# Token-scale prologue (split image load and abs-max) and the loading of the stacked query/key parts

A Trainium2 kernel in raw Bass, reviewed for correctness before it was run.

## The reference

~~~python
import numpy as np
import jax
import jax.numpy as jnp
def _softmax(x, axis=-1):
    return jax.nn.softmax(x, axis=axis)
def _gelu(x):
    return jax.nn.gelu(x, approximate=True)
def _silu(x):
    return jax.nn.silu(x)
def _sigmoid(x):
    return jax.nn.sigmoid(x)
def _layernorm(x, axis=-1, eps=1e-05):
    m = jnp.mean(x, axis=axis, keepdims=True)
    v = jnp.var(x, axis=axis, keepdims=True)
    return (x - m) / jnp.sqrt(v + eps)
def _scatter_add(tgt, idx, src, axis=0):
    return tgt.at[idx].add(src)
def _segment_sum(src, seg, n):
    return jax.ops.segment_sum(src, seg, n)
kernel_name = 'mk_vit_tower_d1_tok_img768_r4_5db87c'
def setup_inputs(seed: int=0):
    np.random.seed(seed)
    _w = jnp.asarray
    def _rec_inputs():
        import jax
        import jax.numpy as jnp
        _rk = jax.random.key(seed)
        x = 7.57192e-06 + 1.00007 * jax.random.normal(jax.random.fold_in(_rk, 1), (4, 3, 112, 112), jnp.float32)
        return x
    x = _rec_inputs()
    def _L0_tok_setup():
        import jax, jax.numpy as jnp
        import numpy as np
        QMAX = 127.0
        def fake_quant(v):
            s = jnp.maximum(jnp.max(jnp.abs(v)), 1e-08) / QMAX
            return jnp.round(jnp.clip(v / s, -QMAX, QMAX)) * s
        key = jax.random.key(seed)
        k1, k2, k3 = jax.random.split(key, 3)
        B, C, H, W = (64, 3, 224, 224)
        D, P = (192, 8)
        x = jax.random.normal(k1, (B, C, H, W), dtype=jnp.float32)
        w = jax.random.normal(k2, (D, C, P, P), dtype=jnp.float32) * 0.02
        b = jax.random.normal(k3, (D,), dtype=jnp.float32) * 0.02
        return {'x': x, 'w': w, 'b': b}
    _L0_tok_all = _L0_tok_setup()
    _L0_tok_in = {k: v for k, v in _L0_tok_all.items() if k in ('w', 'b')}
    del _L0_tok_all
    def _L0_attn_setup():
        import jax, jax.numpy as jnp
        import numpy as np
        B, N, E, H = (8, 256, 192, 12)
        HD = E // H
        key = jax.random.key(seed)
        k1, k2, k3, k4, k5 = jax.random.split(key, 5)
        s = 0.02
        return {'query': jax.random.normal(k1, (B, N, E), dtype=jnp.float32), 'qkv_w': jax.random.normal(k2, (3 * E, E), dtype=jnp.float32) * s, 'qkv_b': jax.random.normal(k3, (3 * E,), dtype=jnp.float32) * s, 'out_w': jax.random.normal(k4, (E, E), dtype=jnp.float32) * s, 'out_b': jax.random.normal(k5, (E,), dtype=jnp.float32) * s}
    _L0_attn_all = _L0_attn_setup()
    _L0_attn_in = {k: v for k, v in _L0_attn_all.items() if k in ('qkv_w', 'qkv_b', 'out_w', 'out_b')}
    del _L0_attn_all
    def _L0_ffn_setup():
        import jax, jax.numpy as jnp
        import numpy as np
        D_MODEL = 192
        N_EXPERTS = 16
        TOP_K = 2
        D_FF = 4 * D_MODEL
        B, L = (4, 512)
        key = jax.random.key(seed)
        ks = jax.random.split(key, 6)
        s_in = 1.0 / np.sqrt(D_MODEL)
        s_ff = 1.0 / np.sqrt(D_FF)
        x = jax.random.normal(ks[0], (B, L, D_MODEL), dtype=jnp.float32)
        Wr = jax.random.uniform(ks[1], (N_EXPERTS, D_MODEL), jnp.float32, -s_in, s_in)
        W1 = jax.random.uniform(ks[2], (N_EXPERTS, D_MODEL, D_FF), jnp.float32, -s_in, s_in)
        b1 = jax.random.uniform(ks[3], (N_EXPERTS, D_FF), jnp.float32, -s_in, s_in)
        W2 = jax.random.uniform(ks[4], (N_EXPERTS, D_FF, D_MODEL), jnp.float32, -s_ff, s_ff)
        b2 = jax.random.uniform(ks[5], (N_EXPERTS, D_MODEL), jnp.float32, -s_ff, s_ff)
        return {'x': x, 'Wr': Wr, 'W1': W1, 'b1': b1, 'W2': W2, 'b2': b2}
    _L0_ffn_all = _L0_ffn_setup()
    _L0_ffn_in = {k: v for k, v in _L0_ffn_all.items() if k in ('Wr', 'W1', 'b1', 'W2', 'b2')}
    del _L0_ffn_all
    return {'x': x, 'L0_tok_w': _L0_tok_in['w'], 'L0_tok_b': _L0_tok_in['b'], 'L0_attn_qkv_w': _L0_attn_in['qkv_w'], 'L0_attn_qkv_b': _L0_attn_in['qkv_b'], 'L0_attn_out_w': _L0_attn_in['out_w'], 'L0_attn_out_b': _L0_attn_in['out_b'], 'L0_ffn_Wr': _L0_ffn_in['Wr'], 'L0_ffn_W1': _L0_ffn_in['W1'], 'L0_ffn_b1': _L0_ffn_in['b1'], 'L0_ffn_W2': _L0_ffn_in['W2'], 'L0_ffn_b2': _L0_ffn_in['b2']}
def reference(x, L0_tok_w, L0_tok_b, L0_attn_qkv_w, L0_attn_qkv_b, L0_attn_out_w, L0_attn_out_b, L0_ffn_Wr, L0_ffn_W1, L0_ffn_b1, L0_ffn_W2, L0_ffn_b2):
    import jax
    import jax.numpy as jnp
    def _L0_tok_ref(x, w, b):
        import jax, jax.numpy as jnp
        import numpy as np
        QMAX = 127.0
        def fake_quant(v):
            s = jnp.maximum(jnp.max(jnp.abs(v)), 1e-08) / QMAX
            return jnp.round(jnp.clip(v / s, -QMAX, QMAX)) * s
        B, C, H, W = x.shape
        D, _, P, _ = w.shape
        gh, gw = (H // P, W // P)
        xq = fake_quant(x)
        wq = fake_quant(w)
        xp = xq.reshape(B, C, gh, P, gw, P)
        out = jnp.einsum('bchpwq,dchq->bhwd', xp.transpose(0, 1, 2, 3, 4, 5), wq, optimize=True) if False else jnp.einsum('bcxpyq,dcpq->bxyd', xp, wq)
        out = out + b
        out = out.reshape(B, gh * gw, D)
        return out
    def _L0_attn_ref(query, qkv_w, qkv_b, out_w, out_b):
        import jax, jax.numpy as jnp
        import numpy as np
        B, N, E, H = (8, 256, 192, 12)
        HD = E // H
        b, n, e = query.shape
        scale = HD ** (-0.5)
        qkv = query @ qkv_w.T + qkv_b
        qkv = qkv.reshape(b, n, 3, H, HD)
        q = qkv[:, :, 0].transpose(0, 2, 1, 3)
        k = qkv[:, :, 1].transpose(0, 2, 1, 3)
        v = qkv[:, :, 2].transpose(0, 2, 1, 3)
        attn = jnp.einsum('bhqd,bhkd->bhqk', q, k) * scale
        attn = jax.nn.softmax(attn, axis=-1)
        x = jnp.einsum('bhqk,bhkd->bhqd', attn, v)
        x = x.transpose(0, 2, 1, 3).reshape(b, n, e)
        return x @ out_w.T + out_b
    def _L0_ffn_ref(x, Wr, W1, b1, W2, b2):
        import jax, jax.numpy as jnp
        import numpy as np
        D_MODEL = 192
        N_EXPERTS = 16
        TOP_K = 2
        D_FF = 4 * D_MODEL
        B, L = (4, 512)
        logits = jnp.einsum('bld,ed->ble', x, Wr)
        probs = jax.nn.softmax(logits, axis=-1)
        top_p, top_idx = jax.lax.top_k(probs, TOP_K)
        gating = jnp.sum(jax.nn.one_hot(top_idx, N_EXPERTS, dtype=probs.dtype) * top_p[..., None], axis=-2)
        gate_e = jnp.moveaxis(gating, -1, 0)
        def step(y, params):
            W1e, b1e, W2e, b2e, ge = params
            h = jax.nn.gelu(jnp.einsum('bld,df->blf', x, W1e) + b1e, approximate=False)
            out = jnp.einsum('blf,fd->bld', h, W2e) + b2e
            return (y + ge[..., None] * out, None)
        y0 = jnp.zeros_like(x)
        y, _ = jax.lax.scan(step, y0, (W1, b1, W2, b2, gate_e))
        return x + y
    h = _L0_tok_ref(x, L0_tok_w, L0_tok_b)
    h = h + _L0_attn_ref(_layernorm(h, axis=-1), L0_attn_qkv_w, L0_attn_qkv_b, L0_attn_out_w, L0_attn_out_b)
    h = h + _L0_ffn_ref(_layernorm(h, axis=-1), L0_ffn_Wr, L0_ffn_W1, L0_ffn_b1, L0_ffn_W2, L0_ffn_b2)
    return h
_drawn_inputs = setup_inputs
def setup_inputs(seed=0):
    import zlib
    import numpy as np
    out = dict(_drawn_inputs(seed))
    spreads = {}
    factors = {'L0_attn_qkv_b': 2.925, 'L0_ffn_b1': 25.421, 'L0_ffn_b2': 8.0}
    for name, (base, spread) in spreads.items():
        noise = np.random.default_rng([zlib.crc32(name.encode()), seed]).standard_normal(out[name].shape)
        drawn = base * np.exp(spread * noise) if base else spread * noise
        out[name] = jnp.asarray(drawn.astype(out[name].dtype))
    for name, factor in factors.items():
        out[name] = (out[name] * factor).astype(out[name].dtype)
    return out
~~~

## The kernel before

This version passed the check below.

Parts that the change does not touch are left out, as marked.

~~~python
from contextlib import ExitStack
import concourse.bass as bass
from concourse import mybir
F32 = mybir.dt.float32
BF16 = mybir.dt.bfloat16
U32 = mybir.dt.uint32
I32 = mybir.dt.int32
ALU = mybir.AluOpType
ACT = mybir.ActivationFunctionType
AX = mybir.AxisListType.X
P = 128
IMG = 4
TP = 98
NQ = 2 * TP
NT = 2 * IMG
TOK = NT * TP
D = 192
KC = 96
H, HD = 12, 16
PARTS = 3
STACK = (((0, 1, 2), (3, 4), (5,)), ((0, 3, 5), (1, 4), (2,)))
TILES = 3
XW, YW = 2 * NQ, NQ
LOW = 32
NE, FF = 16, 768
FC = FF // P
CAP = P
NOV = 12
ROW = D + 2
RING = 8
EOG = 4
LAST = NE - 1
W2R = FC * D + FC
HALF = P // 2
PAIRS = FC // 2
W1R = PAIRS * 3 * P
XS_LOADS = ((0, 4), (4, 10), (10, 16))
GATHERED, EARLY = 3, 2
GATHER_BANKS = (4, 6, 7)
COUNTS_BANK = 5
AWAKE = {("A1", 0): 2, ("A3", 1): 4, ("S2", 1): 6,
         ("N", 0): 3, ("N", 1): 3, ("N", 2): 3, ("N", 3): 3,
         ("D1", 3): 1, ("D2", 3): 1, ("D3", 3): 9, ("E1", 3): 1}
AWAKE_TOKENS = 6
AWAKE_GATHER = 2
WARM_SCALES = 2
GROUP = 4
PROBS = 2 * GROUP
MAGIC = 12582912.0
BIG = 65536.0
LARGE = 1e30
EPS = 1e-5
BANKS = (5, 6, 7)
FILL_HEAD, FILL_TAIL = 4, 0
C_ID, C_MAGIC, C_EXPERT, C_E128, C_THR, C_TRI16, C_OVC, C_I12, C_LT = 0, 128, 140, 156, 172, 178, 434, 450, 462
C_PICK = C_LT + TP
C_N = C_PICK + H
# ... lines 58 to 88 left out
def vit_block(nc, xp, wtok, tokb, wqkv, wout, wr, w1, w2, b2, consts, out):
    order = schedule()
    piece, free_from, users = {}, {bank: 0 for bank in BANKS}, {bank: 0 for bank in BANKS}
    for at, (kind, b, _) in enumerate(order):
        if kind in ("B", "C", "L", "G", "Q", "S1", "S2", "R"):
            continue
        for i in range(2 if kind in ("A2", "D1") else 1):
            bank = min(BANKS, key=lambda x: free_from[x])
            if (kind, b) == ("E3", IMG - 1):
                bank = COUNTS_BANK
            assert free_from[bank] <= at + 1
            piece[kind, b, i] = bank, users[bank], len(piece)
            users[bank] += 1
            free_from[bank] = (order.index(("S2", b, 0)) if kind == "A2" else at) + 1
    with ExitStack() as ctx:
        def sb(name, shape, dt=F32):
            return ctx.enter_context(nc.sbuf_tensor(name, shape, dt))
        def sem(name):
            return ctx.enter_context(nc.semaphore(name))
        ps = ctx.enter_context(nc.psum_tensor("ps", [P, 8, 512], F32))
        halves_out = nc.dram_tensor("halves_out", (2 * TOK + (EOG + 1) * CAP, D), F32, kind="Internal").ap()
        slots = nc.dram_tensor("slots", ((NE + NOV) * CAP, ROW), F32, kind="Internal").ap()
        parts_out = nc.dram_tensor("parts_out", (IMG, PARTS, 2 * D, NQ), BF16, kind="Internal").ap()
        con = sb("con", [P, C_N])
        x_sb = sb("x_sb", [TP, 2 * TOK])
        warm = sb("warm", [P, 2])
        xq = sb("xq", [KC, 2, TOK], BF16)
        wt_sb = sb("wt_sb", [KC, 2 * D])
        wtq = sb("wtq", [KC, 2, D], BF16)
        amax = sb("amax", [KC, 2])
        qs = sb("qs", [2, 4])
        sc = sb("sc", [P, 5])
        ones = sb("ones", [P, P])
        onesb = sb("onesb", [TP, TP], BF16)
        ltb = sb("ltb", [TP, TP], BF16)
        wqkv_sb = sb("wqkv_sb", [P, 2, 3 * D])
        wo_sb = sb("wo_sb", [P, 2, D])
        wr_sb = sb("wr_sb", [P, 2, NE])
        minus = sb("minus", [P, P], BF16)
        rowb = sb("rowb", [TP, D])
        h = sb("h", [TP, NT, D])
        stats = sb("stats", [TP, NT, 6])
        mv = sb("mv", [TP, NT, 2])
        rstd = sb("rstd", [TP, NT])
        var = sb("var", [TP, NT])
        power = sb("power", [TP, NT])
        xn1 = sb("xn1", [TP, NT, D])
        xnT = sb("xnT", [P, 2, NQ])
        token_room = sb("token_room", [P, TOK])
        pick_room = sb("pick_room", [P, TOK + 2])
        parts = sb("parts", [P, PARTS, TILES * NQ], BF16)
        room = sb("room", [P, 3 * H * NQ])
# ... lines 141 to 147 left out
        probs = [half.rearrange("p (b k n) -> p b k n", b=GROUP, k=2)
                 for half in (x_sb[:, 0:GROUP * 2 * NQ], prob_more[:, :])]
        oT = sb("oT", [P, 2, 3, NQ])
        rec = sb("rec", [TP, 2, H])
# ... lines 152 to 182 left out
        xsT = view(9 * CAP).rearrange("p (b k n) -> p b k n", b=3, k=3)
        extra_hT = (parts[:, :, :].rearrange("p q n -> p (q n)")[:, 0:2 * FC * CAP].bitcast(F32)
                    .rearrange("p (m n) -> p m n", m=FC))
        xe = view(GATHERED * D).rearrange("p (e d) -> p e d", e=GATHERED)
        eo = view(2 * D).rearrange("p (b d) -> p b d", b=2)
        eog = view((EOG + 1) * D).rearrange("p (b d) -> p b d", b=EOG + 1)
        token_no = token_room[:, :]
        slot_int, slot_no = token_room[0:TP, 0:CAP].bitcast(I32), token_room[0:TP, CAP:2 * CAP]
        at_slot = prob_more[:, 0:(IMG - EARLY) * 2 * GATHERED * CAP].rearrange("p (t n) -> p t n",
                                                                               t=(IMG - EARLY) * 2)
        one_hot, last_id = pick_room[:, 0:TOK], pick_room[:, TOK:TOK + 2]
        split_in = [x_sb[:, 0:NT * D].rearrange("p (t d) -> p t d", t=NT), h]
        extra_cmp = view(NE * NE)[0:TP, :]
        extra_e = view(3 * NE)[0:TP, :].rearrange("p (i e) -> p i e", i=3)
        extra_val = view(2 * NT * NE)[0:TP, :].rearrange("p (i t e) -> p i t e", i=2, t=NT)
        extra_sel = view(2 * NT * NE)[0:TP, :].rearrange("p (k t e) -> p k t e", k=2, t=NT)
        extra_slotf = view(2 * NT)[0:TP, :].rearrange("p (k t) -> p k t", k=2)
        extra_slot = view(2 * NT)[0:TP, :].bitcast(U32).rearrange("p (k t) -> p k t", k=2)
        extra_idf = view(NOV + 1)[0:1, :]
        extra_id = view(NOV + 1)[0:1, :].bitcast(I32)
        ident = con[:, C_ID:C_ID + P]
        con_in, x_in, wt_in, small_in, row_in, pad_in = (sem(n) for n in
            ("con_in", "x_in", "wt_in", "small_in", "row_in", "pad_in"))
        ring_in = [sem(f"ring_in{i}") for i in range(RING)]
        scales_ready, clipped, weights_quantised = sem("scales_ready"), sem("clipped"), sem("weights_quantised")
        dve_link, pool_link = sem("dve_link"), sem("pool_link")
        pool_set = sem("pool_set")
        padded = sem("padded")
        amax_ready, amax_turned, scale_diag, scale_spread, quantised = (sem(n) for n in
            ("amax_ready", "amax_turned", "scale_diag", "scale_spread", "quantised"))
        tok_done, h_ready, xn1_ready = sem("tok_done"), sem("h_ready"), sem("xn1_ready")
        misc_ready = sem("misc_ready")
        bank_read = {bank: sem(f"bank_read{bank}") for bank in BANKS}
        var_ready, rstd_ready = sem("var_ready"), sem("rstd_ready")
        part_ready, rest_ready, stack_in = sem("part_ready"), sem("rest_ready"), sem("stack_in")
        part_stored = [sem(f"part_stored{p}") for p in range(PARTS)]
        vaug_ready, minus_ready, ltb_ready, copied = (sem(n) for n in ("vaug_ready", "minus_ready", "ltb_ready", "copied"))
        mxp_ready, pick_ready, rows_zeroed = sem("mxp_ready"), sem("pick_ready"), sem("rows_zeroed")
        s_done, mx_ready = sem("s_done"), sem("mx_ready")
        st_done, exp_done, pv_done, oT_ready = (sem(n) for n in ("st_done", "exp_done", "pv_done", "oT_ready"))
        xn2_ready, lexp_ready, mask_ready, slot_ready, base_ready, rows_ready = (sem(n) for n in
            ("xn2_ready", "lexp_ready", "mask_ready", "slot_ready", "base_ready", "rows_ready"))
        halves_zeroed, scattered = sem("halves_zeroed"), sem("scattered")
        xs_in = [sem(f"xs_in{i}") for i in range(len(XS_LOADS))]
        t_done, xsT_ready, w1_done, gelu_done, w2_done, eo_ready, eog_ready = (sem(n) for n in
            ("t_done", "xsT_ready", "w1_done", "gelu_done", "w2_done", "eo_ready", "eog_ready"))
# ... lines 229 to 242 left out
        def load_of(e):
            return next(i for i, (first, end) in enumerate(XS_LOADS) if first <= e < end)
        block = ctx.enter_context(nc.Block())
        def bank_of(kind, b, i=0):
# ... lines 247 to 271 left out
        def later_tiles(eng, n, tile):
            with eng.If(n > 1):
                with eng.Fori(1, NOV) as i:
                    with eng.If(i < n):
                        tile(i)
        def bring_half(eng, k):
            for i in range(EOG):
                eng.wait_ge(added[i], 16 * len(range(i, LAST, EOG)))
            eng.wait_ge(extras_out, 1)
            eng.wait_ge(base_ready, IMG)
            for c in range(0, IMG, 2):
                at = TOK * k + NQ * c
                eng.dma_start(split_in[k][:, 2 * c:2 * c + 4, :],
                              halves_out[at:at + 2 * NQ, :].rearrange("(t p) d -> p t d", p=TP)
                              ).then_inc(halves_in[c // 2], 16)
        def store_out(eng, c):
            eng.wait_ge(out_ready, c + 1)
            eng.dma_start(out[NQ * c:NQ * (c + 1), :].rearrange("(t p) d -> p t d", p=TP),
                          base[:, 2 * c:2 * c + 2, :]).then_inc(out_done, 16)
        @block.sync
        def _(sp):
            sp.dma_start(x_sb[0:KC, :], xp).then_inc(x_in, 16)
            sp.dma_start(wt_sb[:, :], wtok).then_inc(wt_in, 16)
            sp.dma_start(wqkv_sb[:, :, :], wqkv).then_inc(small_in, 16)
            sp.dma_start(wo_sb[:, :, :], wout).then_inc(small_in, 16)
            sp.dma_start(wr_sb[:, :, :], wr).then_inc(small_in, 16)
            def load_first(e):
                r = e % RING
                sp.dma_start(ring1[:, r, :], w1[e]).then_inc(ring_in[r], 16)
            def load_second(e):
                r = e % RING
                sp.dma_start(ring2[:, r, :], w2[e]).then_inc(ring_in[r], 16)
                sp.dma_start(ringb[:, r, :], b2[e:e + 1, :].to_broadcast([P, D])).then_inc(ring_in[r], 16)
            def store_parts(b):
                for p in range(PARTS):
                    sp.wait_ge(part_ready, 2 * PARTS * b + 2 * p + 2)
                    sp.dma_start(parts_out[b, p].rearrange("(t p) n -> p t n", p=P),
                                 parts[:, p, :].rearrange("p (t n) -> p t n", t=TILES)).then_inc(part_stored[p], 16)
            def load_stacks(b):
                for p in range(PARTS):
                    sp.wait_ge(part_stored[p], 16 * (b + 1))
                    for i, stack in ((0, qst), (1, kst)):
                        for row in STACK[i][p]:
                            sp.dma_start(stack[HD * row:HD * (row + 1), b % 3, :, :],
                                         parts_out[b, p, D * i:D * (i + 1), :].rearrange("(f h) n -> f h n", h=H)
                                         ).then_inc(stack_in, 16)
            for kind, b, s in order:
                if kind == "S2":
                    store_parts(b)
                if kind == "S2" and b < 3:
                    load_stacks(b)
                if kind == "R":
                    sp.wait_ge(st_done, H * (b - 2))
                    load_stacks(b)
                if kind == "C" and s % 3 == 1:
                    sp.wait_ge(st_done, H * b + s)
                    if s % 2:
                        load_first(2 * b + s // 6)
                    else:
                        load_second(2 * b + s // 6)
                if kind == "E1" and b == 0:
                    sp.dma_start(halves_out[0:2 * TOK, :].rearrange("(t p) d -> p t d", p=TP),
                                 padrow[0:TP, 0, 0:D].unsqueeze(1).to_broadcast([TP, 2 * NT, D])
                                 ).then_inc(halves_zeroed, 16)
            sp.wait_ge(st_done, H * IMG)
            sp.wait_ge(scattered, 16 * 4 * EARLY)
            sp.dma_start(xe, slots[0:GATHERED * CAP, 0:D].rearrange("(e p) c -> p e c", p=CAP)).then_inc(early_in, 16)
            sp.wait_ge(scattered, 16 * 2 * NT)
            for i, (first, end) in enumerate(XS_LOADS):
                sp.dma_start(xs[:, first:end, :],
                             slots[first * CAP:end * CAP, :].rearrange("(e p) c -> p e c", p=CAP)
                             ).then_inc(xs_in[i], 16)
            for e in range(RING, NE):
# ... lines 345 to 347 left out
            def load_extra(i):
# ... lines 349 to 351 left out
                sp.dma_start(ring2[:, 0, :], w2[bass.ds(e, 1), :, :].rearrange("e p f -> (e p) f")
                             ).then_inc(extra_in, 16)
                sp.dma_start(ringb[:, 0, :], b2[bass.ds(e, 1), :].to_broadcast([P, D])).then_inc(extra_in, 16)
                sp.dma_start(xs[:, 0, :], slots[bass.ds(i * CAP + NE * CAP, CAP), :]).then_inc(extra_in, 16)
            n = extra_tiles(sp)
# ... lines 357 to 372 left out
        def _(pool):
            nc.gpsimd.iota(tokid[:, :, :], pattern=[[TOK, 2], [TP, NT]], base=0,
                           channel_multiplier=1).then_inc(pool_link, 1)
            nc.gpsimd.memset(padrow[:, :, 0:ROW - 1], 0.0).then_inc(pool_link, 1)
            nc.gpsimd.iota(padrow[:, :, ROW - 1:ROW].bitcast(U32), pattern=[[CAP, EOG + 1], [0, 1]], base=2 * TOK,
                           channel_multiplier=1).then_inc(pool_set, 1)
            pool.wait_ge(pool_link, 1)
            for k in range(2):
                nc.gpsimd.tensor_copy(rows[k][:, :, ROW - 1:ROW].bitcast(U32),
                                      tokid[:, k, :].unsqueeze(2)).then_inc(pool_set, 1)
            nc.gpsimd.memset(vaug[:, :, :, :, HD:32], 1.0).then_inc(pool_set, 1)
            nc.gpsimd.memset(power[:, :], -0.5).then_inc(pool_set, 1)
            nc.gpsimd.iota(slot_int, pattern=[[1, CAP]], base=0, channel_multiplier=0).then_inc(numbers_set, 1)
# ... lines 386 to 402 left out
            def scatter(b):
                if b == 0:
                    pool.wait_ge(pad_in, 16 * (EOG + 1))
                    pool.wait_ge(pool_set, 3)
                if b == EARLY:
# ... lines 408 to 468 left out
        def _(act):
            act.dma_start(con[:, :], consts).then_inc(con_in, 16)
            act.wait_ge(pool_link, 2)
            nc.scalar.activation(warm[:, 0:1], padrow[:, 0, 0:1], ACT.Exp)
            act.dma_start(rowb[:, :], tokb.to_broadcast([TP, D])).then_inc(row_in, 16)
            act.wait_ge(pool_set, 1)
            for i in range(EOG):
                act.dma_start(slots[0:NE * CAP, :].rearrange("(t i p) c -> i p t c", i=EOG, p=CAP)[i],
                              padrow[:, i, :].unsqueeze(1).to_broadcast([P, NE // EOG, ROW])).then_inc(pad_in, 16)
            act.dma_start(slots[NE * CAP:(NE + NOV) * CAP, :].rearrange("(t p) c -> p t c", p=CAP),
                          padrow[:, EOG, :].unsqueeze(1).to_broadcast([P, NOV, ROW])).then_inc(pad_in, 16)
            act.wait_ge(con_in, 16)
            nc.scalar.copy(ltb[:, :], con[0:TP, C_LT:C_LT + TP]).then_inc(ltb_ready, 1)
            nc.scalar.activation(minus[:, :], ident, ACT.Copy, scale=-1.0).then_inc(minus_ready, 1)
            nc.scalar.copy(pick, con[:, C_PICK:C_PICK + H].unsqueeze(2).to_broadcast([P, H, TP])).then_inc(pick_ready, 1)
            for b in range(IMG):
                act.wait_ge(clipped, b + 1)
# ... lines 486 to 501 left out
            for kind, b, s in order:
# ... lines 503 to 511 left out
                if kind == "A3":
# ... lines 513 to 515 left out
                    if b >= 3:
                        act.wait_ge(pv_done, H // GROUP * (b - 2))
                    nc.scalar.copy(vaug[:, b % 3, :, :, 0:HD],
                                   ps[0:TP, bank_of(kind, b), 0:2 * D].rearrange("p (t h d) -> p t h d", t=2, h=H)
                                   ).then_inc(freed_by(kind, b), 1)
                if kind == "C":
# ... lines 522 to 525 left out
                    nc.scalar.activation(prob(n),
                                         ps[0:TP, 2 + n % 2, 0:2 * NQ].rearrange("p (k n) -> p k n", k=2),
                                         ACT.Exp, scale=HD ** -0.5).then_inc(exp_done, 1)
                    if n % GROUP == GROUP - 1 and n >= GROUP:
                        bring_group(act, n // GROUP - 1)
# ... lines 531 to 568 left out
                    act.wait_ge(w2_done, 2 * (e - 1))
                act.wait_ge(w1_done, 2 * (e + 1))
                for m in range(FC):
                    nc.scalar.activation(hT[:, e % 2, m, :], hidden_block(e, m), ACT.Gelu,
                                         bias=ring2[:, e % RING, FC * D + m:FC * D + m + 1]
                                         ).then_inc(gelu_done, 1)
            later_tiles(act, n, later_tile)
            bring_half(act, 1)
            for c in range(1, IMG, 2):
                store_out(act, c)
        @block.vector
        def _(dve):
            links = [0]
            def link(ins):
                links[0] += 1
                ins.then_inc(dve_link, 1)
                dve.wait_ge(dve_link, links[0])
            V = nc.vector
            link(V.memset(ones[:, :], 1.0))
            link(V.memset(acc[:, 0, :], 0.0))
            link(V.memset(onesb[:, :], 1.0))
            dve.wait_ge(con_in, 16)
            dve.wait_ge(wt_in, 16)
            V.tensor_reduce(amax[:, 1:2], wt_sb[:, :], AX, ALU.max,
                            apply_absolute_value=True).then_inc(amax_ready, 1)
            dve.wait_ge(x_in, 16)
            V.tensor_reduce(amax[:, 0:1], x_sb[0:KC, :], AX, ALU.max,
                            apply_absolute_value=True).then_inc(amax_ready, 1)
            dve.wait_ge(amax_turned, 1)
            link(V.tensor_reduce(qs[:, 0:1], ps[0:2, 5, 0:KC], AX, ALU.max))
            link(V.tensor_scalar(qs[:, 1:2], qs[:, 0:1], 1e-8, 1.0 / 127.0, ALU.max, ALU.mult))
            V.tensor_scalar(qs[:, 2:4], con[0:2, C_ID:C_ID + 2], qs[:, 1:2], None, ALU.mult).then_inc(scale_diag, 1)
            dve.wait_ge(scale_spread, 1)
            link(V.tensor_copy(sc[:, 0:2], ps[:, 5, 256:258]))
            link(V.tensor_tensor(sc[:, 2:3], sc[:, 0:1], sc[:, 1:2], ALU.mult))
            V.reciprocal(sc[:, 3:5], sc[:, 0:2]).then_inc(scales_ready, 1)
            dve.wait_ge(scales_ready, 1)
            halves = wt_sb[:, :].rearrange("p (k n) -> p k n", k=2)
            V.tensor_scalar(halves, halves, sc[0:KC, 4:5], 127.0, ALU.mult, ALU.min).then_inc(dve_link, 1)
            links[0] += 1
            for b in range(IMG):
                V.tensor_scalar(image(x_sb[0:KC, :], b), image(x_sb[0:KC, :], b), sc[0:KC, 3:4], 127.0,
                                ALU.mult, ALU.min).then_inc(dve_link, 1)
                links[0] += 1
                if b == 0:
                    dve.wait_ge(dve_link, links[0] - 1)
                    link(V.tensor_scalar(halves, halves, -127.0, MAGIC, ALU.max, ALU.add))
                    V.tensor_scalar(wtq[:, :, :], halves, MAGIC, None, ALU.subtract).then_inc(weights_quantised, 1)
                else:
                    dve.wait_ge(dve_link, links[0])
                V.tensor_scalar(image(x_sb[0:KC, :], b), image(x_sb[0:KC, :], b), -127.0, MAGIC,
                                ALU.max, ALU.add).then_inc(clipped, 1)
            def embed(b):
                dve.wait_ge(tok_done, b + 1)
                V.scalar_tensor_tensor(h[:, 2 * b:2 * b + 2, :],
                                       ps[0:TP, b, 0:2 * D].rearrange("p (t d) -> p t d", t=2), sc[0:TP, 2:3],
                                       rowb[:, :].unsqueeze(1).to_broadcast([TP, 2, D]),
                                       ALU.mult, ALU.add).then_inc(h_ready, 1)
            def moments(tiles):
# ... lines 628 to 639 left out
            def over_experts(ap):
                return ap.unsqueeze(2).to_broadcast([TP, 2, NE])
            def constant(c):
                return con[0:TP, c:c + NE].unsqueeze(1).to_broadcast([TP, 2, NE])
            def choose(b):
                t2 = slice(2 * b, 2 * b + 2)
                logits = ps[0:TP, bank_of("E2", b), 0:2 * NE].rearrange("p (t e) -> p t e", t=2)
                for t in range(2):
                    last = V.max(best[:, t, :], logits[:, t, :])
                link(last)
                for t in range(2):
                    last = V.max_index(best_at[:, t, :], best[:, t, :], logits[:, t, :])
                link(last)
                link(V.tensor_tensor(oh[:, :, t2, :],
                                     con[0:TP, C_EXPERT:C_EXPERT + NE].unsqueeze(1).unsqueeze(1)
                                     .to_broadcast([TP, 2, 2, NE]),
                                     best_at[:, :, 0:2].rearrange("p t k -> p k t").unsqueeze(3)
                                     .to_broadcast([TP, 2, 2, NE]), ALU.is_equal))
                if b:
                    dve.wait_ge(acc_ready, b)
# ... lines 660 to 700 left out
            def first_norm(b):
                dve.wait_ge(rstd_ready, b + 1)
                normalise(range(2 * b, 2 * b + 2), xn1, xn1_ready)
            dve.wait_ge(row_in, 16)
            for b in range(IMG):
                embed(b)
# ... lines 707 to 713 left out
            for kind, b, i in order:
                if kind == "B":
# ... lines 716 to 719 left out
                    V.tensor_reduce(mx[:, i // 6, 2 * (i % 6):2 * (i % 6) + 2],
                                    ps[0:TP, n % 2, 0:2 * NQ].rearrange("p (h n) -> p h n", h=2),
                                    AX, ALU.max).then_inc(mx_ready, 1)
                if kind == "N":
                    computed(dve, kind, b)
# ... lines 725 to 848 left out
            def pick_last():
# ... lines 850 to 852 left out
                link(V.tensor_copy(last_id[:, 0:1], xs[:, LAST, ROW - 1:ROW].bitcast(U32)))
                link(V.tensor_scalar(last_id[:, 1:2], last_id[:, 0:1], float(TOK), float(-TOK), ALU.is_ge, ALU.mult))
                link(V.tensor_tensor(last_id[:, 0:1], last_id[:, 0:1], last_id[:, 1:2], ALU.add))
                dve.wait_ge(ids_known, 1)
# ... lines 857 to 895 left out
                dve.wait_ge(picked, c + 1)
                V.tensor_tensor(base[:, two, :], base[:, two, :],
                                ps[0:TP, c, 0:2 * D].rearrange("p (t d) -> p t d", t=2),
                                ALU.add).then_inc(summed, 1)
            for c, two in enumerate(pairs):
                dve.wait_ge(halves_in[c // 2], 32)
                V.tensor_tensor(split_in[0][:, two, :], split_in[0][:, two, :], split_in[1][:, two, :],
                                ALU.add).then_inc(both_ready, 1)
                dve.wait_ge(summed, c + 1)
                dve.wait_ge(both_ready, c + 1)
                V.tensor_tensor(base[:, two, :], base[:, two, :], split_in[0][:, two, :],
                                ALU.add).then_inc(out_ready, 1)
        @block.tensor
        def _(pe):
            mm, tr = nc.tensor.matmul, nc.tensor.transpose
            def stay_awake(count, bank):
                for _ in range(count):
                    mm(ps[:, bank, :], con[:, 0:64].bitcast(BF16), con[:, 0:256].bitcast(BF16), start=True, stop=True)
            def warm_up(columns):
                mm(ps[:, 7, 0:columns], ones[:, :], con[:, 0:columns], start=True, stop=True)
            pe.wait_ge(con_in, 16)
            pe.wait_ge(amax_ready, 2)
            tr(ps[0:2, 5, 0:KC], amax[:, :], ident[0:KC, 0:KC]).then_inc(amax_turned, 1)
            pe.wait_ge(scale_diag, 1)
            mm(ps[:, 5, 256:258], ones[0:2, :], qs[:, 2:4], start=True, stop=True).then_inc(scale_spread, 1)
            for _ in range(WARM_SCALES):
                warm_up(4 * P)
            pe.wait_ge(weights_quantised, 1)
            for t in range(NT):
                if t % 2 == 0:
                    if t:
                        warm_up(P)
                    pe.wait_ge(quantised, t // 2 + 1)
                for k in range(2):
                    last = mm(ps[0:TP, t // 2, D * (t % 2):D * (t % 2 + 1)], xq[:, k, TP * t:TP * (t + 1)],
                              wtq[:, k, :], start=(k == 0), stop=(k == 1))
                if t % 2:
                    last.then_inc(tok_done, 1)
            stay_awake(AWAKE_TOKENS, FILL_HEAD)
            pe.wait_ge(small_in, 48)
            pe.wait_ge(padded, 4)
            pe.wait_ge(minus_ready, 1)
            pe.wait_ge(ltb_ready, 1)
            def values(group, kt):
# ... lines 940 to 948 left out
                for j in range(GROUP):
                    n = GROUP * group + j
                    last = mm(ps[32 * j:32 * j + 32, 4, 0:NQ], vaug[:, b % 3, kt, n % H, :],
                              prob(n)[:, kt, :], start=(kt == 0), stop=(kt == 1), skip_group_check=True)
                if kt == 1:
                    last.then_inc(pv_done, 1)
            def turned_scores(n):
# ... lines 956 to 958 left out
                for kt in range(2):
                    mm(ps[0:TP, 2 + n % 2, NQ * kt:NQ * (kt + 1)],
                       kst[:, b % 3, s, TP * kt:TP * (kt + 1)], qst[:, b % 3, s, :],
                       start=(kt == 0), stop=False, skip_group_check=True)
            def gather_early(e):
                bank = GATHER_BANKS[e]
# ... lines 965 to 969 left out
                for k in range(2):
                    mm(ps[:, bank, CAP * k:CAP * (k + 1)], xe[:, e, HALF * k:HALF * k + P], ident,
                       start=(k == 0), stop=False, skip_group_check=True)
            def gather_image(b, e):
                pe.wait_ge(at_slot_ready, 2 * (e + 1) if b == EARLY else 2 * (GATHERED + e + 1))
                for i in range(2):
                    for k in range(2):
                        last = mm(ps[:, GATHER_BANKS[e], CAP * k:CAP * (k + 1)],
                                  rows[0][:, 2 * b + i, HALF * k:HALF * k + P],
                                  at_slot[:, 2 * (b - EARLY) + i, CAP * e:CAP * (e + 1)], start=False,
                                  stop=(b == IMG - 1 and i == 1), skip_group_check=True)
                        if b == IMG - 1 and i == 1:
                            last.then_inc(t_done, 1)
            for kind, b, s in order:
# ... lines 984 to 986 left out
                if kind == "A1":
                    for t in range(2):
                        pe.wait_ge(xn1_ready, 2 * b + t + 1)
                        for k in range(2):
                            last = tr(ps[0:KC, bank, NQ * k + TP * t:NQ * k + TP * (t + 1)],
                                      xn1[:, 2 * b + t, KC * k:KC * (k + 1)], ident[0:TP, 0:TP])
                    last.then_inc(misc_ready, 1)
                if kind == "A2":
                    read_out(pe, "A1", b)
                    for i, tiles in ((0, (0, 1)), (1, (2,))):
                        bank_is_free(pe, kind, b, i)
                        for n, tile in enumerate(tiles):
                            for k in range(2):
                                last = mm(ps[:, bank_of(kind, b, i), NQ * n:NQ * (n + 1)],
                                          wqkv_sb[:, k, P * tile:P * (tile + 1)], xnT[:, k, :],
                                          start=(n == 0 and k == 0), stop=False, skip_group_check=True)
                        last.then_inc(misc_ready, 1)
                if kind in ("S1", "S2"):
                    p = ("S1", "S2").index(kind)
                    for i, (at, width) in enumerate(((0, XW), (XW, YW))):
                        pe.wait_ge(part_ready, 2 * PARTS * b + 2 * p + i + 1)
                        mm(ps[:, bank_of("A2", b, i), 0:width], minus[:, :], parts[:, p, at:at + width],
                           start=False, stop=(p == 1), skip_group_check=True).then_inc(rest_ready, 1)
                if kind == "A3":
                    for t in range(2):
                        for k in range(2):
                            last = mm(ps[0:TP, bank, D * t:D * (t + 1)], xnT[:, k, TP * t:TP * (t + 1)],
                                      wqkv_sb[:, k, 2 * D:3 * D], start=(k == 0), stop=(k == 1))
                    last.then_inc(misc_ready, 1)
                if kind == "B":
                    n = H * b + s
                    if s == 0:
                        pe.wait_ge(stack_in, 16 * 12 * (b + 1))
                    if n == 0:
                        pe.wait_ge(h_ready, IMG)
                        pe.wait_ge(rows_zeroed, 1)
                    if n >= 2:
                        pe.wait_ge(mx_ready, n - 1)
                    qt = s // 6
                    for j in range(2):
                        hd = 2 * (s % 6) + j
                        last = mm(ps[0:TP, n % 2, NQ * j:NQ * (j + 1)], qst[:, b % 3, hd, TP * qt:TP * (qt + 1)],
                                  kst[:, b % 3, hd, :], start=True, stop=True)
                    last.then_inc(s_done, 1)
                if kind == "N":
                    turned_scores(H * b)
                    pe.wait_ge(mx_ready, H * (b + 1))
                    for t in range(2):
                        last = tr(ps[0:H, bank, TP * t:TP * (t + 1)], mx[:, t, :], ident[0:TP, 0:TP])
                    last.then_inc(misc_ready, 1)
                    turned_scores(H * b + 1)
                if kind == "C":
                    n = H * b + s
                    if s == 0:
# ... lines 1041 to 1045 left out
                    last = mm(ps[0:TP, 2 + n % 2, 0:2 * NQ].rearrange("p (k n) -> p k n", k=2), pick[:, s, :],
                              mxp[:, b % 2, :].unsqueeze(1).to_broadcast([P, 2, NQ]),
                              start=False, stop=True, skip_group_check=True)
                    last.then_inc(st_done, 1)
                    if n >= GROUP and n % GROUP in (1, 2):
# ... lines 1051 to 1054 left out
                if kind == "D1":
                    for t in range(2):
                        bank_is_free(pe, kind, b, t)
                    for r in range(3):
                        pe.wait_ge(oT_ready, 3 * b + r + 1)
                        for t in range(2):
                            last = tr(ps[0:TP, bank_of(kind, b, t), P * r:P * (r + 1)],
                                      oT[:, b % 2, r, TP * t:TP * (t + 1)], ident)
                            if r == 2:
                                last.then_inc(misc_ready, 1)
                if kind == "D2":
                    for t in range(2):
                        read_out(pe, "D1", b, t)
                        for k in range(2):
                            last = tr(ps[0:KC, bank, NQ * k + TP * t:NQ * k + TP * (t + 1)],
                                      otok[:, t, KC * k:KC * (k + 1)], ident[0:TP, 0:TP])
                    last.then_inc(misc_ready, 1)
                if kind == "D3":
# ... lines 1073 to 1078 left out
                if kind == "E1":
                    for t in range(2):
                        pe.wait_ge(xn2_ready, 2 * b + t + 1)
                        for k in range(2):
                            last = tr(ps[0:KC, bank, NQ * k + TP * t:NQ * k + TP * (t + 1)],
                                      rows[0][:, 2 * b + t, KC * k:KC * (k + 1)], ident[0:TP, 0:TP])
                    last.then_inc(misc_ready, 1)
                if kind == "E2":
# ... lines 1087 to 1097 left out
                if kind == "E3":
# ... lines 1099 to 1105 left out
                    mm(ps[0:TP, bank, NE:2 * NE], onesb[:, :], acc[:, b, :], start=False,
                       stop=True).then_inc(misc_ready, 1)
            def count():
                pe.wait_ge(acc_ready, IMG)
                pe.wait_ge(bank_read[COUNTS_BANK], users[COUNTS_BANK])
                mm(ps[0:TP, COUNTS_BANK, 0:NE], onesb[:, :], acc[:, IMG, :], start=True, stop=True).then_inc(counted, 1)
            upper_lower = slice(0, HALF), slice(HALF, P)
            def turn(e, bank, done):
# ... lines 1114 to 1225 left out
def kernel(**inputs):
# ... lines 1227 to 1262 left out
    for name, v in data.items():
        v = np.ascontiguousarray(v)
        arrays[name] = v
        args.append(nc.dram_tensor(name, v.shape, mb.dt.from_np(v.dtype), kind="ExternalInput").ap())
    args.append(nc.dram_tensor("out", (TOK, D), mb.dt.float32, kind="ExternalOutput").ap())
# ... lines 1268 to 1271 left out
~~~

## The change

The image now arrives in two column halves behind the token weights, so the abs-max of the weights and of the first half runs while the second half is still in flight. Each half's maxima are turned by their own transpose, and one reduction over both gives the two quantisation scales. The rows of the query and key stacks are reordered so that copies of one bf16 part lie next to each other. One broadcast DMA then fills several copies, and an image needs seven stack loads instead of twelve.

~~~diff
--- before.py
+++ after.py
@@ -17,9 +17,10 @@
 D = 192
 KC = 96
 H, HD = 12, 16
 PARTS = 3
-STACK = (((0, 1, 2), (3, 4), (5,)), ((0, 3, 5), (1, 4), (2,)))
+STACK = ((((0, 2), (4, 5)), ((2, 4),), ((5, 6),)), (((3, 6),), ((1, 3),), ((0, 1),)))
+LOADS = sum(len(part) for side in STACK for part in side)
 TILES = 3
 XW, YW = 2 * NQ, NQ
 LOW = 32
 NE, FF = 16, 768
@@ -114,9 +115,9 @@
         warm = sb("warm", [P, 2])
         xq = sb("xq", [KC, 2, TOK], BF16)
         wt_sb = sb("wt_sb", [KC, 2 * D])
         wtq = sb("wtq", [KC, 2, D], BF16)
-        amax = sb("amax", [KC, 2])
+        amax = sb("amax", [KC, 4])
         qs = sb("qs", [2, 4])
         sc = sb("sc", [P, 5])
         ones = sb("ones", [P, P])
         onesb = sb("onesb", [TP, TP], BF16)
@@ -200,10 +201,11 @@
         extra_slot = view(2 * NT)[0:TP, :].bitcast(U32).rearrange("p (k t) -> p k t", k=2)
         extra_idf = view(NOV + 1)[0:1, :]
         extra_id = view(NOV + 1)[0:1, :].bitcast(I32)
         ident = con[:, C_ID:C_ID + P]
-        con_in, x_in, wt_in, small_in, row_in, pad_in = (sem(n) for n in
-            ("con_in", "x_in", "wt_in", "small_in", "row_in", "pad_in"))
+        x_in = [sem(f"x_in{k}") for k in range(2)]
+        con_in, wt_in, small_in, row_in, pad_in = (sem(n) for n in
+            ("con_in", "wt_in", "small_in", "row_in", "pad_in"))
         ring_in = [sem(f"ring_in{i}") for i in range(RING)]
         scales_ready, clipped, weights_quantised = sem("scales_ready"), sem("clipped"), sem("weights_quantised")
         dve_link, pool_link = sem("dve_link"), sem("pool_link")
         pool_set = sem("pool_set")
@@ -289,10 +291,11 @@
             eng.dma_start(out[NQ * c:NQ * (c + 1), :].rearrange("(t p) d -> p t d", p=TP),
                           base[:, 2 * c:2 * c + 2, :]).then_inc(out_done, 16)
         @block.sync
         def _(sp):
-            sp.dma_start(x_sb[0:KC, :], xp).then_inc(x_in, 16)
             sp.dma_start(wt_sb[:, :], wtok).then_inc(wt_in, 16)
+            for k in range(2):
+                sp.dma_start(x_sb[0:KC, TOK * k:TOK * (k + 1)], xp[:, TOK * k:TOK * (k + 1)]).then_inc(x_in[k], 16)
             sp.dma_start(wqkv_sb[:, :, :], wqkv).then_inc(small_in, 16)
             sp.dma_start(wo_sb[:, :, :], wout).then_inc(small_in, 16)
             sp.dma_start(wr_sb[:, :, :], wr).then_inc(small_in, 16)
             def load_first(e):
@@ -310,12 +313,12 @@
             def load_stacks(b):
                 for p in range(PARTS):
                     sp.wait_ge(part_stored[p], 16 * (b + 1))
                     for i, stack in ((0, qst), (1, kst)):
-                        for row in STACK[i][p]:
-                            sp.dma_start(stack[HD * row:HD * (row + 1), b % 3, :, :],
+                        for begin, end in STACK[i][p]:
+                            sp.dma_start(stack[HD * begin:HD * end, b % 3, :, :],
                                          parts_out[b, p, D * i:D * (i + 1), :].rearrange("(f h) n -> f h n", h=H)
-                                         ).then_inc(stack_in, 16)
+                                         .unsqueeze(0).to_broadcast([end - begin, HD, H, NQ])).then_inc(stack_in, 16)
             for kind, b, s in order:
                 if kind == "S2":
                     store_parts(b)
                 if kind == "S2" and b < 3:
@@ -586,17 +589,18 @@
             V = nc.vector
             link(V.memset(ones[:, :], 1.0))
             link(V.memset(acc[:, 0, :], 0.0))
             link(V.memset(onesb[:, :], 1.0))
+            dve.wait_ge(wt_in, 16)
+            link(V.tensor_reduce(amax[:, 1:2], wt_sb[:, :], AX, ALU.max, apply_absolute_value=True))
+            V.tensor_copy(amax[:, 3:4], amax[:, 1:2]).then_inc(amax_ready, 1)
+            for k in range(2):
+                dve.wait_ge(x_in[k], 16)
+                V.tensor_reduce(amax[:, 2 * k:2 * k + 1], x_sb[0:KC, TOK * k:TOK * (k + 1)], AX, ALU.max,
+                                apply_absolute_value=True).then_inc(amax_ready, 1)
             dve.wait_ge(con_in, 16)
-            dve.wait_ge(wt_in, 16)
-            V.tensor_reduce(amax[:, 1:2], wt_sb[:, :], AX, ALU.max,
-                            apply_absolute_value=True).then_inc(amax_ready, 1)
-            dve.wait_ge(x_in, 16)
-            V.tensor_reduce(amax[:, 0:1], x_sb[0:KC, :], AX, ALU.max,
-                            apply_absolute_value=True).then_inc(amax_ready, 1)
-            dve.wait_ge(amax_turned, 1)
-            link(V.tensor_reduce(qs[:, 0:1], ps[0:2, 5, 0:KC], AX, ALU.max))
+            dve.wait_ge(amax_turned, 2)
+            link(V.tensor_reduce(qs[:, 0:1], ps[0:2, 5, 0:2 * KC], AX, ALU.max))
             link(V.tensor_scalar(qs[:, 1:2], qs[:, 0:1], 1e-8, 1.0 / 127.0, ALU.max, ALU.mult))
             V.tensor_scalar(qs[:, 2:4], con[0:2, C_ID:C_ID + 2], qs[:, 1:2], None, ALU.mult).then_inc(scale_diag, 1)
             dve.wait_ge(scale_spread, 1)
             link(V.tensor_copy(sc[:, 0:2], ps[:, 5, 256:258]))
@@ -913,10 +917,11 @@
                     mm(ps[:, bank, :], con[:, 0:64].bitcast(BF16), con[:, 0:256].bitcast(BF16), start=True, stop=True)
             def warm_up(columns):
                 mm(ps[:, 7, 0:columns], ones[:, :], con[:, 0:columns], start=True, stop=True)
             pe.wait_ge(con_in, 16)
-            pe.wait_ge(amax_ready, 2)
-            tr(ps[0:2, 5, 0:KC], amax[:, :], ident[0:KC, 0:KC]).then_inc(amax_turned, 1)
+            for k in range(2):
+                pe.wait_ge(amax_ready, k + 2)
+                tr(ps[0:2, 5, KC * k:KC * (k + 1)], amax[:, 2 * k:2 * k + 2], ident[0:KC, 0:KC]).then_inc(amax_turned, 1)
             pe.wait_ge(scale_diag, 1)
             mm(ps[:, 5, 256:258], ones[0:2, :], qs[:, 2:4], start=True, stop=True).then_inc(scale_spread, 1)
             for _ in range(WARM_SCALES):
                 warm_up(4 * P)
@@ -1015,9 +1020,9 @@
                     last.then_inc(misc_ready, 1)
                 if kind == "B":
                     n = H * b + s
                     if s == 0:
-                        pe.wait_ge(stack_in, 16 * 12 * (b + 1))
+                        pe.wait_ge(stack_in, 16 * LOADS * (b + 1))
                     if n == 0:
                         pe.wait_ge(h_ready, IMG)
                         pe.wait_ge(rows_zeroed, 1)
                     if n >= 2:
~~~

## The check

The check is the build for the chip, then a run in the instruction-level simulator with its race detector on. The run must end, and the outputs must be finite and agree with the reference within bounds. The ways it can end:

A. it passes
B. a data race: two accesses to the same memory (SBUF, PSUM or DRAM) that nothing orders, a PSUM bank conflict among them
C. a semaphore race: a wait that different increments can meet, or an increment or clear that is not ordered with a wait and can change what the wait sees
D. deadlock or hang: instructions wait on each other for ever, whether the build finds the cycle, the simulator stops, or the run times out
E. NaN or inf turns up in an output or on the way
F. wrong values: finite, but they differ from the reference by more than the check allows
G. a read of memory that was never written or still holds another tile's data, or an access out of bounds
H. the build refuses the kernel: no space, an operand or instruction that the hardware rules do not allow, or a check of the builder such as low-precision accumulation
I. the chip stops the program with an error

## The review, before the run

**Stack row pairing.** The new `STACK` gives q part 0 rows 0, 1 and 4, part 1 rows 2 and 3, and part 2 row 5. On the k side, part 0 has rows 3 to 5, part 1 has rows 1 and 2, and part 2 has row 0.
- Row by row the products are q0k2, q0k1, q1k1, q1k0, q0k0, q2k0. These are the same six products as before, and every row 0 to 5 is filled once per side.
- `B` and `turned_scores` contract over all rows of `qst` and `kst`, so only the summation order changes. That is an fp32 rounding effect.

**Stack counts.** `LOADS` is 4 + 3 = 7. `load_stacks` issues two q loads for part 0, one each for parts 1 and 2, and one k load per part, also 7. The wait `16 * LOADS * (b + 1)` therefore matches 112 per image. Loads of a later image may share `stack_in` with an earlier image's wait, but they come from the same issuing queue and under the same schedule as in the version that passed.

**Stack DMA shape.** This place deserves the least trust. The destination `stack[HD * begin:HD * end, b % 3, :, :]` is [32, 12, 196], or 16 or 48 rows. The source is four-dimensional, such as [2, 16, 12, 196] with a zero leading step.
- Element counts agree: 32·12·196 = 2·16·12·196. Row-major order puts copy r, feature f on partition 16r + f, which is what is wanted.
- The destination keeps its partitions in dim 0, so it avoids the mis-addressing that the Trainium skill's "DMA: Bandwidth & Descriptors" page describes for later dims that step partitions.
- That page also describes the engine count as taken from each side's own slowest dim, and names a leading zero-stride broadcast as a case. Differing dims are therefore legal for the transfer itself. The cost is only speed, since two or three copies confine such a load to two or three engines.
- The remaining doubt is a builder check for equal shapes. Every other visible DMA has matching ranks.

**Stack reuse.** The fourth image's overwrite of slot 0 is still behind `sp.wait_ge(st_done, H * (b - 2))`. Reads of `parts_out` are still behind `part_stored[p]`.

**amax.** Column 1 is written under `link`, so the copy into column 3 reads settled data.
- The increments of `amax_ready` are copy = 1, first half = 2, second half = 3, all from the in-order Vector stream. The tensor engine waits for 2 and then 3.
- At 2, columns 0 and 1 are complete. At 3, columns 2 and 3 are complete.
- While the first transpose reads columns 0:2, the Vector engine writes only column 2, which is disjoint.
- All four columns are written before they are read.

**PSUM bank 5.** The transposes write columns 0:96 and 96:192 on partitions 0 and 1. The second may clear written-bits, but it leaves the first one's data, as with the four transposes packed into a bank in `A1`. The reduction over `0:2 * KC` waits for `amax_turned` ≥ 2, so no tensor-engine write overlaps it. Row 0 holds image maxima and row 1 the weight maximum twice, so the scales are exact and unchanged. The following matmul writes 256:258 after `scale_diag`, clear of both.

**Image load.** `xp` has 2·784 columns and each half has its own semaphore. The first reduction reads bytes 0 to 3135 of a row while the DMA fills the rest. In-place clipping comes after both waits. `x_in` became a list, and its only visible waiter was updated.

**Other counts.** The extra `link` shifts `dve_link` by one, and `links[0]` shifts the visible waits with it. Moving the Vector engine's `con_in` wait is safe, because `con` is first read for `qs[:, 2:4]`. No cycle arises: the loads do not wait on compute, and the first transpose needs only the constants, the first image half and the weights.

**Space.** `amax` grows by 8 bytes per partition and there is one more semaphore. SBUF looks well filled, but this is a small step.

A 77, B 3, C 4, D 2, E 1, F 3, G 1, H 8, I 1.

Forecast: A

## The result

The version failed with a semaphore race.

~~~text
SemaphoreRace: SP (I-81) increments semaphore 138:stack_in from 112 to 128 and is not ordered after PE (I-2109)'s wait for it >= 112, which can be met by SP (I-65) (incremented it to 16), SP (I-66) (incremented it to 32), SP (I-67) (incremented it to 48), SP (I-69) (incremented it to 64), SP (I-70) (incremented it to 80), SP (I-72) (incremented it to 96), SP (I-73) (incremented it to 112) and also by SP (I-66) (incremented it to 32), SP (I-67) (incremented it to 48), SP (I-69) (incremented it to 64), SP (I-70) (incremented it to 80), SP (I-72) (incremented it to 96), SP (I-73) (incremented it to 112) and this update: on hardware the wait may pass after either.
~~~

## The repair

A later version passed the same check. Against the failing version:

~~~diff
--- before.py
+++ after.py
@@ -210,19 +210,20 @@
         dve_link, pool_link = sem("dve_link"), sem("pool_link")
         pool_set = sem("pool_set")
         padded = sem("padded")
         amax_ready, amax_turned, scale_diag, scale_spread, quantised = (sem(n) for n in
             ("amax_ready", "amax_turned", "scale_diag", "scale_spread", "quantised"))
         tok_done, h_ready, xn1_ready = sem("tok_done"), sem("h_ready"), sem("xn1_ready")
         misc_ready = sem("misc_ready")
         bank_read = {bank: sem(f"bank_read{bank}") for bank in BANKS}
         var_ready, rstd_ready = sem("var_ready"), sem("rstd_ready")
-        part_ready, rest_ready, stack_in = sem("part_ready"), sem("rest_ready"), sem("stack_in")
+        part_ready, rest_ready = sem("part_ready"), sem("rest_ready")
+        stack_in = [sem(f"stack_in{b}") for b in range(IMG)]
         part_stored = [sem(f"part_stored{p}") for p in range(PARTS)]
         vaug_ready, minus_ready, ltb_ready, copied = (sem(n) for n in ("vaug_ready", "minus_ready", "ltb_ready", "copied"))
         mxp_ready, pick_ready, rows_zeroed = sem("mxp_ready"), sem("pick_ready"), sem("rows_zeroed")
         s_done, mx_ready = sem("s_done"), sem("mx_ready")
         st_done, exp_done, pv_done, oT_ready = (sem(n) for n in ("st_done", "exp_done", "pv_done", "oT_ready"))
         xn2_ready, lexp_ready, mask_ready, slot_ready, base_ready, rows_ready = (sem(n) for n in
             ("xn2_ready", "lexp_ready", "mask_ready", "slot_ready", "base_ready", "rows_ready"))
         halves_zeroed, scattered = sem("halves_zeroed"), sem("scattered")
         xs_in = [sem(f"xs_in{i}") for i in range(len(XS_LOADS))]
@@ -311,19 +312,19 @@
                     sp.dma_start(parts_out[b, p].rearrange("(t p) n -> p t n", p=P),
                                  parts[:, p, :].rearrange("p (t n) -> p t n", t=TILES)).then_inc(part_stored[p], 16)
             def load_stacks(b):
                 for p in range(PARTS):
                     sp.wait_ge(part_stored[p], 16 * (b + 1))
                     for i, stack in ((0, qst), (1, kst)):
                         for begin, end in STACK[i][p]:
                             sp.dma_start(stack[HD * begin:HD * end, b % 3, :, :],
                                          parts_out[b, p, D * i:D * (i + 1), :].rearrange("(f h) n -> f h n", h=H)
-                                         .unsqueeze(0).to_broadcast([end - begin, HD, H, NQ])).then_inc(stack_in, 16)
+                                         .unsqueeze(0).to_broadcast([end - begin, HD, H, NQ])).then_inc(stack_in[b], 16)
             for kind, b, s in order:
                 if kind == "S2":
                     store_parts(b)
                 if kind == "S2" and b < 3:
                     load_stacks(b)
                 if kind == "R":
                     sp.wait_ge(st_done, H * (b - 2))
                     load_stacks(b)
                 if kind == "C" and s % 3 == 1:
@@ -1015,19 +1016,19 @@
                 if kind == "A3":
                     for t in range(2):
                         for k in range(2):
                             last = mm(ps[0:TP, bank, D * t:D * (t + 1)], xnT[:, k, TP * t:TP * (t + 1)],
                                       wqkv_sb[:, k, 2 * D:3 * D], start=(k == 0), stop=(k == 1))
                     last.then_inc(misc_ready, 1)
                 if kind == "B":
                     n = H * b + s
                     if s == 0:
-                        pe.wait_ge(stack_in, 16 * LOADS * (b + 1))
+                        pe.wait_ge(stack_in[b], 16 * LOADS)
                     if n == 0:
                         pe.wait_ge(h_ready, IMG)
                         pe.wait_ge(rows_zeroed, 1)
                     if n >= 2:
                         pe.wait_ge(mx_ready, n - 1)
                     qt = s // 6
                     for j in range(2):
                         hd = 2 * (s % 6) + j
                         last = mm(ps[0:TP, n % 2, NQ * j:NQ * (j + 1)], qst[:, b % 3, hd, TP * qt:TP * (qt + 1)],
~~~

## Why

**The fault.** All images' stack loads increment one semaphore, `.then_inc(stack_in, 16)`. The tensor engine waits on a running total, `pe.wait_ge(stack_in, 16 * LOADS * (b + 1))`. With `LOADS` = 7 the waits are for 112, 224, 336 and 448. I-2109's wait for 112 is therefore image 0's, before its first `B` matmul.

A total of 112 proves that image 0's loads are done only if no other increment can arrive first. Image 1's loads can. `if kind == "S2" and b < 3:` calls `load_stacks(b)` behind that image's own `part_ready` and `part_stored[p]` waits. Neither is a wait for the tensor engine to pass its image 0 wait, and the message says that I-81 is not ordered after it. Of the two branches that load stacks, only the `"R"` branch waits on score progress, `sp.wait_ge(st_done, H * (b - 2))`.

**The message, counted out.** I-65 to I-67 are image 0's three part 0 loads. I-69 and I-70 are part 1, and I-72 and I-73 are part 2. The gaps at I-68 and I-71 fit the `part_stored` waits. `store_parts(1)` is three waits and three stores, which fills I-74 to I-79. I-80 fits image 1's wait on `part_stored[0]`, so I-81 is image 1's first load.

The observed order was seven times 16, then I-81 from 112 to 128. The tool's second set drops I-65 and adds I-81, which also makes 112. In that order the wait passes without I-65, the load that fills rows 0 and 1 of `qst`.

**Why it appeared now.** The earlier version shared `stack_in` in the same way, with `16 * 12 * (b + 1)`, and passed. The visible difference on this semaphore is the number and shape of the loads. Each old load had 16 rows on both sides, so by the engine-count rule on the Trainium skill's "DMA: Bandwidth & Descriptors" page it ran on 16 engines. The sources now start with a zero-step dim of 2 or 3 for four of the seven loads, I-65 and I-81 among them. By the same rule these run on two or three engines.

The likely reading is that, through SP's waits on the later full-width stores of the same queue (`part_stored[p]`), the detector drew an order between the full-width loads of two images that it does not draw for narrower ones. The page itself denies that completion is FIFO per issuing engine.

**The repair.** Three lines act together: `stack_in = [sem(f"stack_in{b}") for b in range(IMG)]`, `.then_inc(stack_in[b], 16)`, and `pe.wait_ge(stack_in[b], 16 * LOADS)`. `load_stacks` serves images 0 to 2 under `S2` and the last under `R`. Each semaphore then gets exactly seven increments, 112 in all, and a wait for 112 needs every one of them.

This is a cure: no other image's transfer can stand in for a missing load. The remaining line only takes `stack_in` out of the old tuple. The broadcast loads, `LOADS`, the split image load and the abs-max changes stay as they were in the version that passed, so none of them is wrong by itself under this check.

**Not settled.** The detector's exact rule is not shown. I-65 and I-81 have the same shape and queue, yet are treated as unordered, so a simple rule of order among equal engine sets does not explain the message. `schedule()` is left out, so the image order on the sync engine is inferred from instruction numbers.

## On a chip

Harm on a chip is doubtful and not run: the tool says that on hardware the wait may pass after either, and the Trainium skill's "DMA: Bandwidth & Descriptors" page reports stale data on trn2 when two in-flight DMAs share a semaphore, which here would put stale `qst` rows into the scores. Against that, I-81 follows the wait for image 1's part 0 store, a 128-row transfer on 16 engines by that page's rule. The strongly ordered increments of that store land only after each engine's earlier writes, which should include image 0's loads.

## The review in hindsight

The review reached the right semaphore and let it go: "Loads of a later image may share `stack_in` with an earlier image's wait, but they come from the same issuing queue and under the same schedule as in the version that passed." Two things were assumed there. One is that a common issuing queue orders completions. The other is that the earlier pass carries over although the transfers had changed shape.

It had a fact that bears on this in hand in the next section: "The cost is only speed, since two or three copies confine such a load to two or three engines." The engine count also decides how many of a load's 16 completion increments wait for its data at all, so this belonged in the semaphore argument.

The visible code was enough to raise the suspicion. `load_stacks(b)` under `S2` contains no wait on the tensor engine, while `16 * LOADS * (b + 1)` is a running total over images. Matching 7 loads to 112 shows that the count is reachable, but not that only image 0's loads can reach it. C was given 4 in 100.

## What to carry to other kernels

For every wait on a DMA semaphore, ask which increments could make up the number, besides checking that the total is right. If a later round's transfers can be issued before the earlier round's wait has passed, while the earlier round's transfers may still be in flight, give each round its own semaphore or make the issuing engine wait for the earlier round first. When a change alters the shape or engine count of DMAs on a shared semaphore, redo the ordering argument: an earlier pass does not carry over.
